# Per-sample channel mixing, GELU feed-forward and residual add

A Trainium2 kernel in raw Bass, and a series of changes to it. Each change is traced through the code, then its result is given.

The kernel works in two halves of eight 128-row tiles, with x held in acc as the running output. The GpSimd engine builds a block-diagonal wdiag from the chosen condition weights and adds b2 to acc. The tensor engine runs cond, first and second through four banks each of first_ps and second_ps, with first and second over 16 groups of 256 hidden columns per half. The scalar and vector engines split y, w1, w2 and h into float32r high and low parts, so each product in first and second becomes three matmuls, and the vector engine adds the results into acc. The sync queue streams weights and stores results, and counting semaphores order the queues against each other.

## The reference

~~~python
import numpy as np
import jax
import jax.numpy as jnp
def _softmax(x, axis=-1):
    return jax.nn.softmax(x, axis=axis)
def _gelu(x):
    return jax.nn.gelu(x, approximate=True)
def _silu(x):
    return jax.nn.silu(x)
def _sigmoid(x):
    return jax.nn.sigmoid(x)
def _layernorm(x, axis=-1, eps=1e-05):
    m = jnp.mean(x, axis=axis, keepdims=True)
    v = jnp.var(x, axis=axis, keepdims=True)
    return (x - m) / jnp.sqrt(v + eps)
def _scatter_add(tgt, idx, src, axis=0):
    return tgt.at[idx].add(src)
def _segment_sum(src, seg, n):
    return jax.ops.segment_sum(src, seg, n)
kernel_name = 'mk_adaln_ffn_d1_seqx_r4_7f282e'
def setup_inputs(seed: int=0):
    np.random.seed(seed)
    _w = jnp.asarray
    def _rec_inputs():
        import jax
        import jax.numpy as jnp
        _rk = jax.random.key(seed)
        x = -7.109e-05 + 0.9999 * jax.random.normal(jax.random.fold_in(_rk, 1), (32, 64, 1024), jnp.float32)
        _lenS = 64 - jax.random.randint(jax.random.fold_in(_rk, 7), (32,), 0, max(1, 64 // 4) + 1, jnp.int32)
        _lenS2 = 64 - jax.random.randint(jax.random.fold_in(_rk, 8), (32,), 0, max(1, 64 // 4) + 1, jnp.int32)
        itok_B_0_15 = jax.random.randint(jax.random.fold_in(_rk, 11), (32,), 0, 16, jnp.int32)
        return (x, itok_B_0_15)
    x, itok_B_0_15 = _rec_inputs()
    def _L0_cond_setup():
        import jax, jax.numpy as jnp
        import numpy as np
        B, C, T = (64, 64, 1024)
        S, D = (16, 64)
        key = jax.random.key(seed)
        k1, k2, k3 = jax.random.split(key, 3)
        x = jax.random.normal(k1, (B, C, T), dtype=jnp.float32)
        condition = jax.random.randint(k2, (B,), 0, S, dtype=jnp.int64)
        bound = float(np.sqrt(6.0 / C))
        weights = jax.random.uniform(k3, (S, C, D), dtype=jnp.float32, minval=-bound, maxval=bound)
        return {'x': x, 'condition': condition, 'weights': weights}
    _L0_cond_all = _L0_cond_setup()
    _L0_cond_in = {k: v for k, v in _L0_cond_all.items() if k in ('weights',)}
    del _L0_cond_all
    def _L0_ffn_setup():
        import jax, jax.numpy as jnp
        import numpy as np
        B, S, D, F = (4, 512, 1024, 4096)
        key = jax.random.key(seed)
        k = jax.random.split(key, 5)
        scale_in = 1.0 / np.sqrt(D)
        scale_out = 1.0 / np.sqrt(F)
        return {'input': jax.random.normal(k[0], (B, S, D), dtype=jnp.float32), 'inter_w': jax.random.normal(k[1], (D, F), dtype=jnp.float32) * scale_in, 'inter_b': jax.random.normal(k[2], (F,), dtype=jnp.float32) * 0.02, 'output_w': jax.random.normal(k[3], (F, D), dtype=jnp.float32) * scale_out, 'output_b': jax.random.normal(k[4], (D,), dtype=jnp.float32) * 0.02}
    _L0_ffn_all = _L0_ffn_setup()
    _L0_ffn_in = {k: v for k, v in _L0_ffn_all.items() if k in ('inter_w', 'inter_b', 'output_w', 'output_b')}
    del _L0_ffn_all
    return {'x': x, 'itok_B_0_15': itok_B_0_15, 'L0_cond_weights': _L0_cond_in['weights'], 'L0_ffn_inter_w': _L0_ffn_in['inter_w'], 'L0_ffn_inter_b': _L0_ffn_in['inter_b'], 'L0_ffn_output_w': _L0_ffn_in['output_w'], 'L0_ffn_output_b': _L0_ffn_in['output_b']}
def reference(x, itok_B_0_15, L0_cond_weights, L0_ffn_inter_w, L0_ffn_inter_b, L0_ffn_output_w, L0_ffn_output_b):
    import jax
    import jax.numpy as jnp
    def _L0_cond_ref(x, condition, weights):
        import jax, jax.numpy as jnp
        import numpy as np
        B, C, T = (64, 64, 1024)
        S, D = (16, 64)
        W = weights[condition]
        return jnp.einsum('bct,bcd->bdt', x, W)
    def _L0_ffn_ref(input, inter_w, inter_b, output_w, output_b):
        import jax, jax.numpy as jnp
        import numpy as np
        B, S, D, F = (4, 512, 1024, 4096)
        h = jax.nn.gelu(jnp.einsum('bsd,df->bsf', input, inter_w) + inter_b, approximate=True)
        out = jnp.einsum('bsf,fd->bsd', h, output_w) + output_b
        return out
    x = x + _L0_ffn_ref(_L0_cond_ref(x, itok_B_0_15, L0_cond_weights), L0_ffn_inter_w, L0_ffn_inter_b, L0_ffn_output_w, L0_ffn_output_b)
    return x
_drawn_inputs = setup_inputs
def setup_inputs(seed=0):
    import zlib
    import numpy as np
    out = dict(_drawn_inputs(seed))
    spreads = {}
    factors = {'L0_ffn_inter_b': 5.585, 'L0_ffn_output_b': 3.976}
    for name, (base, spread) in spreads.items():
        noise = np.random.default_rng([zlib.crc32(name.encode()), seed]).standard_normal(out[name].shape)
        drawn = base * np.exp(spread * noise) if base else spread * noise
        out[name] = jnp.asarray(drawn.astype(out[name].dtype))
    for name, factor in factors.items():
        out[name] = (out[name] * factor).astype(out[name].dtype)
    return out
~~~

## The kernel

This version passes the check below.

~~~python
from contextlib import ExitStack
import concourse.bass as bass
from concourse import mybir
F32 = mybir.dt.float32
F32R = mybir.dt.float32r
I32 = mybir.dt.int32
ALU = mybir.AluOpType
ACT = mybir.ActivationFunctionType
P = 128
BANK = 512
HALVES = 2
GROUP = 256
def build(nc, x, itok, cond_w, w1, b1, w2, b2, out):
    B, C, D = x.shape
    SETS = cond_w.shape[0]
    F = w1.shape[1]
    PER = P // C
    TILES = B // PER // HALVES
    CHUNKS = TILES * P // BANK
    CT = TILES // CHUNKS
    KB = D // P
    DH = D // BANK
    FB = GROUP // P
    NG = F // GROUP
    FT = CHUNKS * FB
    ST = TILES * DH
    CST = ST // CHUNKS
    RING = 4
    YB = BANK // P
    YC = CT * KB // YB
    YT = CHUNKS * YC
    assert PER == 2 and FT == 4 and CHUNKS == 2 and DH == 2 and FB == 2
    x_tok = x.rearrange("(h j s) c t -> h (s c) j t", h=HALVES, s=PER)
    out_tok = out.rearrange("(h j s) c t -> h (s c) j t", h=HALVES, s=PER)
    w1_v = w1.rearrange("(k p) f -> p k f", p=P)
    w2_v = w2.rearrange("(g b p) d -> g p b d", p=P, b=FB)
    with ExitStack() as ctx:
        def sb(name, shape, dt=F32):
            return ctx.enter_context(nc.sbuf_tensor(name, shape, dt))
        def sem(name):
            return ctx.enter_context(nc.semaphore(name))
        acc = sb("acc", [P, HALVES, TILES, D])
        cond_all = sb("cond_all", [P, SETS, C])
        wdiag = sb("wdiag", [P, TILES, P])
        y_hi = sb("y_hi", [P, KB, TILES * P], F32R)
        y_lo = sb("y_lo", [P, KB, TILES * P], F32R)
        w1_raw = sb("w1_raw", [P, KB, GROUP])
        w1_hi = sb("w1_hi", [P, KB, GROUP], F32R)
        w1_lo = sb("w1_lo", [P, KB, GROUP], F32R)
        w2_raw = sb("w2_raw", [P, FB, D])
        w2_hi = sb("w2_hi", [P, FB, D], F32R)
        w2_lo = sb("w2_lo", [P, FB, D], F32R)
        h_full = sb("h_full", [P, BANK])
        h_hi = sb("h_hi", [P, FB, TILES * P], F32R)
        h_lo = sb("h_lo", [P, FB, TILES * P], F32R)
        b2_all = sb("b2_all", [P, D])
        b1_rows = sb("b1_rows", [F // P, P])
        b1_col = sb("b1_col", [P, F // P])
        b1_now = sb("b1_now", [P, FB])
        ident = sb("ident", [F // P, F // P])
        itok_sb = sb("itok_sb", [1, B], I32)
        first_ps = ctx.enter_context(nc.psum_tensor("first_ps", [P, FT, BANK], F32))
        second_ps = ctx.enter_context(nc.psum_tensor("second_ps", [P, RING, BANK], F32))
        itok_in = sem("itok_in")
        cond_in = sem("cond_in")
        wdiag_set = sem("wdiag_set")
        wdiag_zero = sem("wdiag_zero")
        x_in = [[sem(f"x_in_{h}_{j}") for j in range(TILES)] for h in range(HALVES)]
        b1_in = sem("b1_in")
        b2_in = sem("b2_in")
        w1_start_in = [sem(f"w1_start_in_{b}") for b in range(FB)]
        w1_in = sem("w1_in")
        w2_in = sem("w2_in")
        ident_zero = sem("ident_zero")
        ident_made = sem("ident_made")
        b1_turned = sem("b1_turned")
        b1_ready = sem("b1_ready")
        b1_set = sem("b1_set")
        cond_done = sem("cond_done")
        y_hi_made = sem("y_hi_made")
        y_ready = sem("y_ready")
        bias_added = sem("bias_added")
        w1_hi_made = sem("w1_hi_made")
        w1_ready = sem("w1_ready")
        w2_hi_made = sem("w2_hi_made")
        w2_ready = sem("w2_ready")
        first_done = sem("first_done")
        gelu_done = sem("gelu_done")
        h_ready = sem("h_ready")
        second_done = sem("second_done")
        acc_added = sem("acc_added")
        out_done = sem("out_done")
        block = ctx.enter_context(nc.Block())
        def chunk(c):
            return slice(c * BANK, (c + 1) * BANK)
        def blk(b):
            return slice(b * P, (b + 1) * P)
        def y_bank(u):
            return (first_ps if u < YC else second_ps)[:, u % RING, :].rearrange("p (k t) -> p k t", k=YB)
        def y_of(part, u):
            j, q = divmod(u, KB // YB)
            return part[:, q * YB:(q + 1) * YB, blk(j)]
        @block.sync
        def _(sp):
            def load_x(h, j):
                sp.dma_start(acc[:, h, j, :], x_tok[h, :, j, :]).then_inc(x_in[h][j], 16)
            def load_w1(g, n):
                sp.wait_ge(w1_ready, n * FB)
                sp.dma_start(w1_raw[:], w1_v[:, :, bass.ds(g * GROUP, GROUP)]).then_inc(w1_in, 16)
            def load_w2(g, n):
                if not (isinstance(n, int) and n == 0):
                    sp.wait_ge(w2_ready, n * FB)
                sp.dma_start(w2_raw[:], w2_v[bass.ds(g, 1)].rearrange("o p b d -> p (o b) d")).then_inc(w2_in, 16)
            sp.dma_start(itok_sb[:], itok.rearrange("(o b) -> o b", o=1)).then_inc(itok_in, 16)
            for b in range(FB):
                for j in range(b * CT // FB, (b + 1) * CT // FB):
                    load_x(0, j)
                sp.dma_start(w1_raw[:, :, blk(b)], w1_v[:, :, blk(b)]).then_inc(w1_start_in[b], 16)
            for j in range(CT, TILES):
                load_x(0, j)
            load_w2(0, 0)
            sp.dma_start(b2_all[:], b2.partition_broadcast(P)).then_inc(b2_in, 16)
            load_w1(1, 1)
            for j in range(TILES):
                load_x(1, j)
            load_w2(1, 1)
            for h in range(HALVES):
                if h > 0:
                    load_w1(0, h * NG)
                    load_w2(0, h * NG)
                    for j in range(TILES):
                        sp.wait_ge(acc_added, (h * NG - 1) * ST + (j + 1) * DH)
                        sp.dma_start(out_tok[h - 1, :, j, :], acc[:, h - 1, j, :]).then_inc(out_done, 16)
                with sp.Fori(2 if h == 0 else 1, NG) as g:
                    load_w1(g, h * NG + g)
                    load_w2(g, h * NG + g)
            h = HALVES - 1
            for j in range(TILES):
                sp.wait_ge(acc_added, (HALVES * NG - 1) * ST + (j + 1) * DH)
                sp.dma_start(out_tok[h, :, j, :], acc[:, h, j, :]).then_inc(out_done, 16)
            sp.wait_ge(out_done, 16 * HALVES * TILES)
        @block.gpsimd
        def _(pool):
            nc.gpsimd.memset(wdiag[0:C, :, C:P], 0.0).then_inc(wdiag_zero, 1)
            nc.gpsimd.memset(wdiag[C:P, :, 0:C], 0.0).then_inc(wdiag_zero, 1)
            nc.gpsimd.memset(ident[:], 0.0).then_inc(ident_zero, 1)
            pool.wait_ge(ident_zero, 1)
            nc.gpsimd.affine_select(out=ident[:], in_=ident[:], compare_op=ALU.not_equal, fill=1.0, base=0,
                                    pattern=[[-1, F // P]], channel_multiplier=1).then_inc(ident_made, 1)
            def pick_cond(h):
                with pool.Fori(0, TILES) as j:
                    for s in range(PER):
                        which = pool.value_load(itok_sb[0:1, bass.ds((h * TILES + j) * PER + s, 1)],
                                                min_val=0, max_val=SETS - 1)
                        rows = slice(s * C, (s + 1) * C)
                        nc.gpsimd.tensor_copy(wdiag[rows, bass.ds(j, 1), rows],
                                              cond_all[rows, bass.ds(which, 1), :]).then_inc(wdiag_set, 1)
                pool.wait_ge(wdiag_set, (h + 1) * TILES * PER)
            pool.wait_ge(itok_in, 16)
            pool.wait_ge(cond_in, 32)
            pick_cond(0)
            pool.wait_ge(b2_in, 16)
            for h in range(HALVES):
                for c in range(CHUNKS):
                    pool.wait_ge(cond_done, h * YT + (c + 1) * YC)
                    if c == CHUNKS - 1 and h + 1 < HALVES:
                        pool.wait_ge(bias_added, h * TILES + c * CT)
                        pick_cond(h + 1)
                    for j in range(c * CT, (c + 1) * CT):
                        nc.gpsimd.tensor_tensor(acc[:, h, j, :], acc[:, h, j, :], b2_all[:],
                                                ALU.add).then_inc(bias_added, 1)
        @block.tensor
        def _(pe):
            def cond(h, c):
                if h > 0:
                    if c == 0:
                        pe.wait_ge(gelu_done, h * NG * FT)
                    else:
                        pe.wait_ge(acc_added, h * NG * ST)
                banks = first_ps if c == 0 else second_ps
                for j in range(c * CT, (c + 1) * CT):
                    pe.wait_ge(x_in[h][j], 16)
                    pe.wait_ge(wdiag_set, (h * TILES + j + 1) * PER)
                    for q in range(KB // YB):
                        u = j * KB // YB + q
                        if u % YC >= RING:
                            pe.wait_ge(y_ready, h * YT + u - RING + 1)
                        for k in range(YB):
                            last = nc.tensor.matmul(banks[:, u % RING, blk(k)], acc[:, h, j, blk(q * YB + k)],
                                                    wdiag[:, j, :], start=True, stop=True)
                        last.then_inc(cond_done, 1)
            def first(n, c, b):
                for k in range(KB):
                    for i, (w, y) in enumerate(((w1_hi, y_hi), (w1_hi, y_lo), (w1_lo, y_hi))):
                        last = nc.tensor.matmul(first_ps[:, c * FB + b, :], w[:, k, blk(b)], y[:, k, chunk(c)],
                                                start=(k == 0 and i == 0), stop=(k == KB - 1 and i == 2))
                last.then_inc(first_done, 1)
            def first_of_half(h):
                n = h * NG
                for c in range(CHUNKS):
                    for b in range(FB):
                        pe.wait_ge(y_ready, h * YT + (c + 1) * YC)
                        if c == 0:
                            pe.wait_ge(w1_ready, n * FB + b + 1)
                        elif n > 0:
                            pe.wait_ge(gelu_done, (n - 1) * FT + c * FB + b + 1)
                        first(n, c, b)
                        if c == 0 and b == 0:
                            cond(h, 1)
            def first_of_group(n):
                for c in range(CHUNKS):
                    for b in range(FB):
                        if c == 0:
                            pe.wait_ge(w1_ready, n * FB + b + 1)
                        pe.wait_ge(gelu_done, (n - 1) * FT + c * FB + b + 1)
                        first(n, c, b)
            def second(n):
                pe.wait_ge(w2_ready, (n + 1) * FB)
                for t in range(ST):
                    j, d = divmod(t, DH)
                    if t % CST == 0:
                        pe.wait_ge(h_ready, n * FT + (t // CST + 1) * FB)
                    if not (isinstance(n, int) and n == 0 and t < RING):
                        pe.wait_ge(acc_added, n * ST + t - RING + 1)
                    for b in range(FB):
                        for i, (a, w) in enumerate(((h_hi, w2_hi), (h_hi, w2_lo), (h_lo, w2_hi))):
                            last = nc.tensor.matmul(second_ps[:, t % RING, :], a[:, b, blk(j)], w[:, b, chunk(d)],
                                                    start=(b == 0 and i == 0), stop=(b == FB - 1 and i == 2))
                    last.then_inc(second_done, 1)
            pe.wait_ge(b1_in, 16)
            pe.wait_ge(ident_made, 1)
            nc.tensor.matmul(second_ps[:, 0, 0:F // P], b1_rows[:], ident[:], start=True, stop=True).then_inc(b1_turned, 1)
            pe.wait_ge(wdiag_zero, 2)
            cond(0, 0)
            pe.wait_ge(b1_ready, 1)
            for h in range(HALVES):
                first_of_half(h)
                first_n = h * NG
                if h == 0:
                    second(0)
                    first_of_group(1)
                    first_n = 1
                with pe.Fori(first_n, h * NG + NG - 1) as n:
                    second(n)
                    first_of_group(n + 1)
                if h + 1 < HALVES:
                    cond(h + 1, 0)
                second(h * NG + NG - 1)
        @block.scalar
        def _(act):
            def y_parts(h, units):
                if h > 0:
                    act.wait_ge(first_done, h * NG * FT)
                for u in units:
                    act.wait_ge(cond_done, h * YT + u + 1)
                    nc.scalar.activation(y_of(y_hi, u), y_bank(u), ACT.Copy).then_inc(y_hi_made, 1)
            def w1_part(n, b):
                if isinstance(n, int) and n == 0:
                    act.wait_ge(w1_start_in[b], 16)
                else:
                    if b == 0:
                        act.wait_ge(w1_in, n * 16)
                    act.wait_ge(first_done, n * FT - FB + b + 1)
                nc.scalar.activation(w1_hi[:, :, blk(b)], w1_raw[:, :, blk(b)], ACT.Copy).then_inc(w1_hi_made, 1)
            def w2_parts(n):
                act.wait_ge(w2_in, (n + 1) * 16)
                if not (isinstance(n, int) and n == 0):
                    act.wait_ge(second_done, n * ST)
                for b in range(FB):
                    nc.scalar.activation(w2_hi[:, b, :], w2_raw[:, b, :], ACT.Copy).then_inc(w2_hi_made, 1)
            def gelu(n, c, b):
                act.wait_ge(b1_set, n + 1)
                act.wait_ge(first_done, n * FT + c * FB + b + 1)
                if not (isinstance(n, int) and n == 0):
                    act.wait_ge(second_done, (n - 1) * ST + (c + 1) * CST)
                if not (isinstance(n, int) and n == 0 and c == 0 and b == 0):
                    act.wait_ge(h_ready, n * FT + c * FB + b)
                tile = first_ps[:, c * FB + b, :]
                bias = b1_now[:, b:b + 1]
                nc.scalar.activation(h_hi[:, b, chunk(c)], tile, ACT.Gelu_apprx_tanh, bias=bias)
                nc.scalar.activation(h_full[:], tile, ACT.Gelu_apprx_tanh, bias=bias).then_inc(gelu_done, 1)
            for s in range(PER):
                act.dma_start(cond_all[s * C:(s + 1) * C], cond_w.rearrange("s c d -> c s d")).then_inc(cond_in, 16)
            act.dma_start(b1_rows[:], b1.rearrange("(a p) -> a p", p=P)).then_inc(b1_in, 16)
            for h in range(HALVES):
                n = h * NG
                for b in range(FB):
                    y_parts(h, range(b * YC // FB, (b + 1) * YC // FB))
                    w1_part(n, b)
                gelu(n, 0, 0)
                y_parts(h, range(YC, YT))
                gelu(n, 0, 1)
                w2_parts(n)
                gelu(n, 1, 0)
                gelu(n, 1, 1)
                with act.Fori(1, NG) as g:
                    n = h * NG + g
                    for b in range(FB):
                        w1_part(n, b)
                    w2_parts(n)
                    for c in range(CHUNKS):
                        for b in range(FB):
                            gelu(n, c, b)
        @block.vector
        def _(dve):
            def y_parts(h, units):
                for u in units:
                    dve.wait_ge(y_hi_made, h * YT + u + 1)
                    nc.vector.tensor_tensor(y_of(y_lo, u), y_bank(u), y_of(y_hi, u).bitcast(F32),
                                            ALU.subtract).then_inc(y_ready, 1)
            def w1_part(n, b):
                dve.wait_ge(w1_hi_made, n * FB + b + 1)
                nc.vector.tensor_tensor(w1_lo[:, :, blk(b)], w1_raw[:, :, blk(b)], w1_hi[:, :, blk(b)].bitcast(F32),
                                        ALU.subtract).then_inc(w1_ready, 1)
            def w2_part(n, b):
                dve.wait_ge(w2_hi_made, n * FB + b + 1)
                nc.vector.tensor_tensor(w2_lo[:, b, :], w2_raw[:, b, :], w2_hi[:, b, :].bitcast(F32),
                                        ALU.subtract).then_inc(w2_ready, 1)
            def h_part(n, c, b):
                dve.wait_ge(gelu_done, n * FT + c * FB + b + 1)
                nc.vector.tensor_tensor(h_lo[:, b, chunk(c)], h_full[:], h_hi[:, b, chunk(c)].bitcast(F32),
                                        ALU.subtract).then_inc(h_ready, 1)
            def add(n, h, t):
                j, d = divmod(t, DH)
                dve.wait_ge(second_done, n * ST + t + 1)
                nc.vector.tensor_tensor(acc[:, h, j, chunk(d)], second_ps[:, t % RING, :], acc[:, h, j, chunk(d)],
                                        ALU.add).then_inc(acc_added, 1)
            def add_and_split(n, h):
                for t in range(ST):
                    add(n, h, t)
                    if t % RING == RING - 1 and t // RING < FB:
                        w1_part(n + 1, t // RING)
            def set_b1(g):
                nc.vector.tensor_copy(b1_now[:], b1_col[:, bass.ds(g * FB, FB)]).then_inc(b1_set, 1)
            dve.wait_ge(b1_turned, 1)
            nc.vector.tensor_copy(b1_col[:], second_ps[:, 0, 0:F // P]).then_inc(b1_ready, 1)
            for h in range(HALVES):
                n = h * NG
                if h == 0:
                    dve.wait_ge(b1_ready, 1)
                set_b1(0)
                for b in range(FB):
                    y_parts(h, range(b * YC // FB, (b + 1) * YC // FB))
                    if h == 0:
                        w1_part(0, b)
                if h > 0:
                    add_and_split(n - 1, h - 1)
                h_part(n, 0, 0)
                y_parts(h, range(YC, YT))
                h_part(n, 0, 1)
                w2_part(n, 0)
                w2_part(n, 1)
                h_part(n, 1, 0)
                h_part(n, 1, 1)
                dve.wait_ge(bias_added, (h + 1) * TILES)
                with dve.Fori(1, NG) as g:
                    n = h * NG + g
                    set_b1(g)
                    add_and_split(n - 1, h)
                    w2_part(n, 0)
                    h_part(n, 0, 0)
                    w2_part(n, 1)
                    h_part(n, 0, 1)
                    h_part(n, 1, 0)
                    h_part(n, 1, 1)
            for t in range(ST):
                add(HALVES * NG - 1, HALVES - 1, t)
_INS = ["x", "itok_B_0_15", "L0_cond_weights", "L0_ffn_inter_w", "L0_ffn_inter_b", "L0_ffn_output_w", "L0_ffn_output_b"]
def kernel(**inputs):
    import numpy as _np
    import concourse.bacc as _bacc
    from concourse import mybir as _mybir
    from concourse.bass_utils import run_bass_kernel_spmd as _run
    nc = _bacc.Bacc("TRN2", target_bir_lowering=False, num_devices=1)
    arrays, args = {}, []
    for name in _INS:
        a = _np.ascontiguousarray(inputs[name])
        arrays[f"in_{name}_dram"] = a
        args.append(nc.dram_tensor(f"in_{name}_dram", a.shape, _mybir.dt.from_np(a.dtype), kind="ExternalInput").ap())
    out = nc.dram_tensor("out_dram", arrays["in_x_dram"].shape, F32, kind="ExternalOutput").ap()
    build(nc, *args, out)
    r = _run(nc, [arrays], core_ids=[0])
    return r.results[0]["out_dram"]
~~~

## The check

Each version is built for the chip and then run in the instruction-level simulator with its race detector on. The run must end, and the outputs must be finite and agree with the reference within bounds. A version can fail by a data race (a PSUM bank conflict among them), a semaphore race, a deadlock, NaN or inf, wrong values, a read of memory that it has not written, or a refusal by the build. The simulator fills memory that was never written with NaN and refuses most reads of bytes that still belong to an earlier tile.

## Change 1, to the kernel above

~~~diff
--- before.py
+++ after.py
@@ -198,15 +198,15 @@
             def first_of_half(h):
                 n = h * NG
                 for c in range(CHUNKS):
+                    if c > 0:
+                        cond(h, c)
                     for b in range(FB):
-                        pe.wait_ge(y_ready, h * YT + (c + 1) * YC)
+                        pe.wait_ge(y_ready, h * YT + (c + 1) * KB)
                         if c == 0:
                             pe.wait_ge(w1_ready, n * FB + b + 1)
                         elif n > 0:
                             pe.wait_ge(gelu_done, (n - 1) * FT + c * FB + b + 1)
                         first(n, c, b)
-                        if c == 0 and b == 0:
-                            cond(h, 1)
             def first_of_group(n):
                 for c in range(CHUNKS):
                     for b in range(FB):
~~~

The change moves cond(h, 1) from between the first two calls of first to after both, and writes the y_ready threshold in first_of_half with KB in place of YC. Two things are to be checked: whether the new tensor-engine order still meets the order of y_parts, gelu and h_part on the other engines, and whether the new y_ready threshold covers every y_hi and y_lo block that first reads.

The tensor queue now runs `first` for (0, 0) and (0, 1), then `cond(h, c)` with c = 1, then (1, 0) and (1, 1). `first` for (0, 1) needs `w1_ready` at n * FB + 2, which the vector engine reaches in `w1_part(0, b)` or `add_and_split(n - 1, h - 1)`, both ahead of `h_part(n, 0, 0)`. The scalar engine passes `gelu(n, 0, 0)` on `first_done` n * FT + 1, then waits in `y_parts(h, range(YC, YT))` for `cond`. `gelu(n, 0, 1)` needs n * FT + 2, already counted by then. `h_part(n, 0, 0)` needs only the first gelu, so the vector engine reaches units 8 to 15 as `cond` needs. In the second half `cond` also needs `acc_added` at 256, given by the adds ahead of `h_part`. No queue waits on work behind its own wait.

KB is 1024 // 128 = 8, and YC is 4 * 8 // 4 = 8, so the thresholds stay 8 and 16, then 24 and 32. chunk(0) holds units 0 to 7 and chunk(1) units 8 to 15. `y_ready` rises once per unit, after `y_hi_made`, so each threshold covers every block read, and every bank read too.

Verdict: it passes the check.

Result: the version passed the check.

## Change 2, to the kernel above

~~~diff
--- before.py
+++ after.py
@@ -189,8 +189,10 @@
                             last = nc.tensor.matmul(banks[:, u % RING, blk(k)], acc[:, h, j, blk(q * YB + k)],
                                                     wdiag[:, j, :], start=True, stop=True)
                         last.then_inc(cond_done, 1)
-            def first(n, c, b):
+            def first(n, c, b, y_made=None):
                 for k in range(KB):
+                    if y_made is not None and k % YB == 0:
+                        pe.wait_ge(y_ready, y_made + k // YB + 1)
                     for i, (w, y) in enumerate(((w1_hi, y_hi), (w1_hi, y_lo), (w1_lo, y_hi))):
                         last = nc.tensor.matmul(first_ps[:, c * FB + b, :], w[:, k, blk(b)], y[:, k, chunk(c)],
                                                 start=(k == 0 and i == 0), stop=(k == KB - 1 and i == 2))
@@ -199,7 +201,6 @@
                 n = h * NG
                 for c in range(CHUNKS):
                     for b in range(FB):
-                        pe.wait_ge(y_ready, h * YT + (c + 1) * YC)
                         if c == 0:
                             pe.wait_ge(w1_ready, n * FB + b + 1)
                         elif n > 0:
~~~

The change gives first an optional y_made argument that makes it wait on y_ready every YB steps of k, and removes the y_ready wait from first_of_half. Two things are to be checked: whether each first_of_half matmul reads y_hi and y_lo only after they are written, and whether first overwrites a first_ps bank only after y_parts has read it.

`first_of_half` still calls `first(n, c, b)` with three arguments, so `y_made` is None and the new wait is never issued. Before `first(0, 0, 0)` the tensor queue has waited for `y_ready` at 4, in unit 7 of `cond(0, 0)`, and for `w1_ready` at 1. The scalar and vector engines both handle units 0 to 3, then `w1_part` for block 0, then units 4 to 7. So `w1_ready` at 1 proves units 0 to 3 only.

Unit u is tile u // 2, and k = 0 lies in q = 0. The first matmul reads `y[:, k, chunk(c)]`, the columns of tiles 0 to 3, which units 0, 2, 4 and 6 write. The scalar copy of unit 4 into `y_hi` stands behind `w1_part` on its queue, and no wait orders it before this read.

The same matmul writes bank 0 of `first_ps`, where `y_bank(4)` may still be unread by both engines. That is a second fault from the same missing wait; it is met second because a matmul reads its operands before its output lands.

Verdict: it fails with a data race.

Result: the version failed with a data race.

~~~text
RaceCondition: Single-core race (core 0)
READ(y_hi) without proper synchronization with prior op WRITE(y_hi) which is Activation instruction #9, but this READ is only synchronized with Activation instructions through #8.
Prior Instruction I-1715 : ACT Activation wait:S[cond_done]>=5 out=[dt.float32r@y_hi_set+256:[[8192, 128], [1024, 4], [1, 128]]] in=[dt.float32@first_ps_set:[[2048, 128], [1, 512]], 0, 1, 0] func=ActivationFunctionType.Copy  update:S[y_hi_made]++1
Current Instruction I-377 :  PE Matmult wait:S[w1_ready]>=1 out=[dt.float32@first_ps_set:[[2048, 128], [1, 512]]] in=[dt.float32r@y_hi_set:[[8192, 128], [1, 512]], dt.float32r@w1_hi_set:[[2048, 128], [1, 128]]] start_tensor_calc=True stop_tensor_calc=False tile_size=(128, 128) tile_position=(0, 0) 
~~~

## Change 3, to the kernel above

~~~diff
--- before.py
+++ after.py
@@ -9,6 +9,7 @@
 P = 128
 BANK = 512
 HALVES = 2
+WARM = 4
 GROUP = 256
 def build(nc, x, itok, cond_w, w1, b1, w2, b2, out):
     B, C, D = x.shape
@@ -58,6 +59,7 @@
         b1_col = sb("b1_col", [P, F // P])
         b1_now = sb("b1_now", [P, FB])
         ident = sb("ident", [F // P, F // P])
+        table_ahead = sb("table_ahead", [F // P, 1])
         itok_sb = sb("itok_sb", [1, B], I32)
         first_ps = ctx.enter_context(nc.psum_tensor("first_ps", [P, FT, BANK], F32))
         second_ps = ctx.enter_context(nc.psum_tensor("second_ps", [P, RING, BANK], F32))
@@ -111,7 +113,12 @@
                 if not (isinstance(n, int) and n == 0):
                     sp.wait_ge(w2_ready, n * FB)
                 sp.dma_start(w2_raw[:], w2_v[bass.ds(g, 1)].rearrange("o p b d -> p (o b) d")).then_inc(w2_in, 16)
+            def store(h, j, d0, d1):
+                cols = slice(d0 * BANK, d1 * BANK)
+                sp.wait_ge(acc_added, ((h + 1) * NG - 1) * ST + j * DH + d1)
+                sp.dma_start(out_tok[h, :, j, cols], acc[:, h, j, cols]).then_inc(out_done, 16)
             sp.dma_start(itok_sb[:], itok.rearrange("(o b) -> o b", o=1)).then_inc(itok_in, 16)
+            sp.dma_start(cond_all[0:C], cond_w.rearrange("s c d -> c s d")).then_inc(cond_in, 16)
             for b in range(FB):
                 for j in range(b * CT // FB, (b + 1) * CT // FB):
                     load_x(0, j)
@@ -129,16 +136,15 @@
                     load_w1(0, h * NG)
                     load_w2(0, h * NG)
                     for j in range(TILES):
-                        sp.wait_ge(acc_added, (h * NG - 1) * ST + (j + 1) * DH)
-                        sp.dma_start(out_tok[h - 1, :, j, :], acc[:, h - 1, j, :]).then_inc(out_done, 16)
+                        store(h - 1, j, 0, DH)
                 with sp.Fori(2 if h == 0 else 1, NG) as g:
                     load_w1(g, h * NG + g)
                     load_w2(g, h * NG + g)
-            h = HALVES - 1
-            for j in range(TILES):
-                sp.wait_ge(acc_added, (HALVES * NG - 1) * ST + (j + 1) * DH)
-                sp.dma_start(out_tok[h, :, j, :], acc[:, h, j, :]).then_inc(out_done, 16)
-            sp.wait_ge(out_done, 16 * HALVES * TILES)
+            for j in range(TILES - 1):
+                store(HALVES - 1, j, 0, DH)
+            for d in range(DH):
+                store(HALVES - 1, TILES - 1, d, d + 1)
+            sp.wait_ge(out_done, 16 * (HALVES * TILES - 1 + DH))
         @block.gpsimd
         def _(pool):
             nc.gpsimd.memset(wdiag[0:C, :, C:P], 0.0).then_inc(wdiag_zero, 1)
@@ -163,20 +169,15 @@
             for h in range(HALVES):
                 for c in range(CHUNKS):
                     pool.wait_ge(cond_done, h * YT + (c + 1) * YC)
-                    if c == CHUNKS - 1 and h + 1 < HALVES:
-                        pool.wait_ge(bias_added, h * TILES + c * CT)
-                        pick_cond(h + 1)
                     for j in range(c * CT, (c + 1) * CT):
                         nc.gpsimd.tensor_tensor(acc[:, h, j, :], acc[:, h, j, :], b2_all[:],
                                                 ALU.add).then_inc(bias_added, 1)
+                if h + 1 < HALVES:
+                    pool.wait_ge(bias_added, (h + 1) * TILES)
+                    pick_cond(h + 1)
         @block.tensor
         def _(pe):
             def cond(h, c):
-                if h > 0:
-                    if c == 0:
-                        pe.wait_ge(gelu_done, h * NG * FT)
-                    else:
-                        pe.wait_ge(acc_added, h * NG * ST)
                 banks = first_ps if c == 0 else second_ps
                 for j in range(c * CT, (c + 1) * CT):
                     pe.wait_ge(x_in[h][j], 16)
@@ -185,12 +186,18 @@
                         u = j * KB // YB + q
                         if u % YC >= RING:
                             pe.wait_ge(y_ready, h * YT + u - RING + 1)
+                        elif h > 0 and c == 0:
+                            pe.wait_ge(gelu_done, (h * NG - 1) * FT + u % YC + 1)
+                        elif h > 0:
+                            pe.wait_ge(acc_added, h * NG * ST - RING + u % YC + 1)
                         for k in range(YB):
                             last = nc.tensor.matmul(banks[:, u % RING, blk(k)], acc[:, h, j, blk(q * YB + k)],
                                                     wdiag[:, j, :], start=True, stop=True)
                         last.then_inc(cond_done, 1)
-            def first(n, c, b):
+            def first(n, c, b, y_made=None):
                 for k in range(KB):
+                    if y_made is not None and k % YB == 0:
+                        pe.wait_ge(y_ready, y_made + k // YB + 1)
                     for i, (w, y) in enumerate(((w1_hi, y_hi), (w1_hi, y_lo), (w1_lo, y_hi))):
                         last = nc.tensor.matmul(first_ps[:, c * FB + b, :], w[:, k, blk(b)], y[:, k, chunk(c)],
                                                 start=(k == 0 and i == 0), stop=(k == KB - 1 and i == 2))
@@ -199,12 +206,11 @@
                 n = h * NG
                 for c in range(CHUNKS):
                     for b in range(FB):
-                        pe.wait_ge(y_ready, h * YT + (c + 1) * YC)
                         if c == 0:
                             pe.wait_ge(w1_ready, n * FB + b + 1)
                         elif n > 0:
                             pe.wait_ge(gelu_done, (n - 1) * FT + c * FB + b + 1)
-                        first(n, c, b)
+                        first(n, c, b, h * YT + (c + 1) * YC - KB // YB)
                         if c == 0 and b == 0:
                             cond(h, 1)
             def first_of_group(n):
@@ -227,6 +233,9 @@
                             last = nc.tensor.matmul(second_ps[:, t % RING, :], a[:, b, blk(j)], w[:, b, chunk(d)],
                                                     start=(b == 0 and i == 0), stop=(b == FB - 1 and i == 2))
                     last.then_inc(second_done, 1)
+            pe.wait_ge(wdiag_zero, 2)
+            for _ in range(WARM):
+                nc.tensor.matmul(second_ps[0:C, 1, :], wdiag[0:C, 0, C:P], wdiag[0:C, :, C:P], start=True, stop=True)
             pe.wait_ge(b1_in, 16)
             pe.wait_ge(ident_made, 1)
             nc.tensor.matmul(second_ps[:, 0, 0:F // P], b1_rows[:], ident[:], start=True, stop=True).then_inc(b1_turned, 1)
~~~

The change adds warm-up matmuls and a sync-queue cond_all load, splits the last store, moves pick_cond after the bias adds, and makes the cond and first waits finer. Two things are to be checked: whether cond_in at 32 means every write to cond_all has landed, and whether each per-bank wait in cond covers the last reader of the bank it overwrites.

The sync queue now issues `sp.dma_start(cond_all[0:C], ...)` with 16 on `cond_in`. The scalar queue still runs `for s in range(PER):`, whose s = 0 copy also writes rows 0 to 63 of `cond_all` and whose s = 1 copy writes rows 64 to 127. That is three transfers and 48 counts. Neither queue waits before issuing, and the Trainium skill's DMA page says only a waited completion semaphore orders one transfer after another. The two writes of `cond_all[0:C]` therefore race.

Those two writes carry equal values, but the count is damaged as well: `pool.wait_ge(cond_in, 32)` can pass on 32 of the 48 counts with rows 64 to 127 not yet landed. That fault comes later, since the wait can pass that way only after both transfers to rows 0 to 63 have been issued.

In `cond` for h = 1, bank r of `first_ps` waits for `gelu_done` at 61 + r, the count of its last reader in group 15. Bank r of `second_ps` waits for `acc_added` at 253 + r, the add of t = 12 + r. Units past RING wait on `y_ready`. Those waits cover their banks.

Verdict: it fails with a data race.

Result: the version failed with a data race.

~~~text
RaceCondition: Single-core race (core 0)
WRITE(cond_all) without proper synchronization with prior op WRITE(cond_all) that updates cond_in to 16, but this WRITE only waited on cond_in >= 0. Both are SDMA packets (numbered per (queue, engine) ring, over the whole run, in the order their producers registered them): prior is packets on HWDGE queue of Activation (qActDynamicHW) engines 0,1,2,3,4,5,6,7,8,9,10,11,12,13,14,15 (#0 on engine 0); current is packets on HWDGE queue of SP (qSPDynamicHW) engines 0,1,2,3,4,5,6,7,8,9,10,11,12,13,14,15 (#1 on engine 0): different DMA queues, and nothing but a waited semaphore orders packets across qu [cut]
[cut]
~~~

## Change 4, to the kernel above

~~~diff
--- before.py
+++ after.py
@@ -58,6 +58,7 @@
         b1_col = sb("b1_col", [P, F // P])
         b1_now = sb("b1_now", [P, FB])
         ident = sb("ident", [F // P, F // P])
+        table_ahead = sb("table_ahead", [F // P, 1])
         itok_sb = sb("itok_sb", [1, B], I32)
         first_ps = ctx.enter_context(nc.psum_tensor("first_ps", [P, FT, BANK], F32))
         second_ps = ctx.enter_context(nc.psum_tensor("second_ps", [P, RING, BANK], F32))
@@ -111,7 +112,12 @@
                 if not (isinstance(n, int) and n == 0):
                     sp.wait_ge(w2_ready, n * FB)
                 sp.dma_start(w2_raw[:], w2_v[bass.ds(g, 1)].rearrange("o p b d -> p (o b) d")).then_inc(w2_in, 16)
+            def store(h, j, d0, d1):
+                cols = slice(d0 * BANK, d1 * BANK)
+                sp.wait_ge(acc_added, ((h + 1) * NG - 1) * ST + j * DH + d1)
+                sp.dma_start(out_tok[h, :, j, cols], acc[:, h, j, cols]).then_inc(out_done, 16)
             sp.dma_start(itok_sb[:], itok.rearrange("(o b) -> o b", o=1)).then_inc(itok_in, 16)
+            sp.dma_start(cond_all[0:C], cond_w.rearrange("s c d -> c s d")).then_inc(cond_in, 16)
             for b in range(FB):
                 for j in range(b * CT // FB, (b + 1) * CT // FB):
                     load_x(0, j)
@@ -129,16 +135,15 @@
                     load_w1(0, h * NG)
                     load_w2(0, h * NG)
                     for j in range(TILES):
-                        sp.wait_ge(acc_added, (h * NG - 1) * ST + (j + 1) * DH)
-                        sp.dma_start(out_tok[h - 1, :, j, :], acc[:, h - 1, j, :]).then_inc(out_done, 16)
+                        store(h - 1, j, 0, DH)
                 with sp.Fori(2 if h == 0 else 1, NG) as g:
                     load_w1(g, h * NG + g)
                     load_w2(g, h * NG + g)
-            h = HALVES - 1
-            for j in range(TILES):
-                sp.wait_ge(acc_added, (HALVES * NG - 1) * ST + (j + 1) * DH)
-                sp.dma_start(out_tok[h, :, j, :], acc[:, h, j, :]).then_inc(out_done, 16)
-            sp.wait_ge(out_done, 16 * HALVES * TILES)
+            for j in range(TILES - 1):
+                store(HALVES - 1, j, 0, DH)
+            for d in range(DH):
+                store(HALVES - 1, TILES - 1, d, d + 1)
+            sp.wait_ge(out_done, 16 * (HALVES * TILES - 1 + DH))
         @block.gpsimd
         def _(pool):
             nc.gpsimd.memset(wdiag[0:C, :, C:P], 0.0).then_inc(wdiag_zero, 1)
@@ -163,9 +168,6 @@
             for h in range(HALVES):
                 for c in range(CHUNKS):
                     pool.wait_ge(cond_done, h * YT + (c + 1) * YC)
-                    if c == CHUNKS - 1 and h + 1 < HALVES:
-                        pool.wait_ge(bias_added, h * TILES + c * CT)
-                        pick_cond(h + 1)
                     for j in range(c * CT, (c + 1) * CT):
                         nc.gpsimd.tensor_tensor(acc[:, h, j, :], acc[:, h, j, :], b2_all[:],
                                                 ALU.add).then_inc(bias_added, 1)
@@ -185,12 +187,18 @@
                         u = j * KB // YB + q
                         if u % YC >= RING:
                             pe.wait_ge(y_ready, h * YT + u - RING + 1)
+                        elif h > 0 and c == 0:
+                            pe.wait_ge(gelu_done, (h * NG - 1) * FT + u % YC + 1)
+                        elif h > 0:
+                            pe.wait_ge(acc_added, h * NG * ST - RING + u % YC + 1)
                         for k in range(YB):
                             last = nc.tensor.matmul(banks[:, u % RING, blk(k)], acc[:, h, j, blk(q * YB + k)],
                                                     wdiag[:, j, :], start=True, stop=True)
                         last.then_inc(cond_done, 1)
-            def first(n, c, b):
+            def first(n, c, b, y_made=None):
                 for k in range(KB):
+                    if y_made is not None and k % YB == 0:
+                        pe.wait_ge(y_ready, y_made + k // YB + 1)
                     for i, (w, y) in enumerate(((w1_hi, y_hi), (w1_hi, y_lo), (w1_lo, y_hi))):
                         last = nc.tensor.matmul(first_ps[:, c * FB + b, :], w[:, k, blk(b)], y[:, k, chunk(c)],
                                                 start=(k == 0 and i == 0), stop=(k == KB - 1 and i == 2))
@@ -199,12 +207,11 @@
                 n = h * NG
                 for c in range(CHUNKS):
                     for b in range(FB):
-                        pe.wait_ge(y_ready, h * YT + (c + 1) * YC)
                         if c == 0:
                             pe.wait_ge(w1_ready, n * FB + b + 1)
                         elif n > 0:
                             pe.wait_ge(gelu_done, (n - 1) * FT + c * FB + b + 1)
-                        first(n, c, b)
+                        first(n, c, b, h * YT + (c + 1) * YC - KB // YB)
                         if c == 0 and b == 0:
                             cond(h, 1)
             def first_of_group(n):
@@ -279,14 +286,16 @@
                 bias = b1_now[:, b:b + 1]
                 nc.scalar.activation(h_hi[:, b, chunk(c)], tile, ACT.Gelu_apprx_tanh, bias=bias)
                 nc.scalar.activation(h_full[:], tile, ACT.Gelu_apprx_tanh, bias=bias).then_inc(gelu_done, 1)
-            for s in range(PER):
-                act.dma_start(cond_all[s * C:(s + 1) * C], cond_w.rearrange("s c d -> c s d")).then_inc(cond_in, 16)
+            act.dma_start(cond_all[C:P], cond_w.rearrange("s c d -> c s d")).then_inc(cond_in, 16)
             act.dma_start(b1_rows[:], b1.rearrange("(a p) -> a p", p=P)).then_inc(b1_in, 16)
+            act.wait_ge(ident_made, 1)
+            nc.scalar.activation(table_ahead[:], ident[:, 0:1], ACT.Gelu_apprx_tanh)
             for h in range(HALVES):
                 n = h * NG
-                for b in range(FB):
-                    y_parts(h, range(b * YC // FB, (b + 1) * YC // FB))
-                    w1_part(n, b)
+                y_parts(h, range(0, YT // TILES))
+                w1_part(n, 0)
+                y_parts(h, range(YT // TILES, YC))
+                w1_part(n, 1)
                 gelu(n, 0, 0)
                 y_parts(h, range(YC, YT))
                 gelu(n, 0, 1)
@@ -339,11 +348,13 @@
                 if h == 0:
                     dve.wait_ge(b1_ready, 1)
                 set_b1(0)
-                for b in range(FB):
-                    y_parts(h, range(b * YC // FB, (b + 1) * YC // FB))
-                    if h == 0:
-                        w1_part(0, b)
-                if h > 0:
+                y_parts(h, range(0, YT // TILES))
+                if h == 0:
+                    w1_part(0, 0)
+                y_parts(h, range(YT // TILES, YC))
+                if h == 0:
+                    w1_part(0, 1)
+                else:
                     add_and_split(n - 1, h - 1)
                 h_part(n, 0, 0)
                 y_parts(h, range(YC, YT))
~~~

The change splits the cond_all load over two queues, preloads the Gelu table, reorders y_parts and w1_part, makes waits finer, splits the last store, and removes pick_cond from the bias loop. Two things are to be checked: whether first's y_made waits cover the y_hi and y_lo blocks read, and whether wdiag and wdiag_set reach what cond needs in each half.

`first` gets y_made = h * 16 + (c + 1) * 8 - 2. For h = 0 and c = 0 it waits for `y_ready` at 7 before k = 0 and at 8 before k = 4. Steps k = 0 to 3 read units 0, 2, 4 and 6, and steps 4 to 7 read the odd units up to 7. For c = 1 the waits are 15 and 16. Every block read is covered.

`wdiag_set` rises only in `pick_cond`, by 8 trips of 2 copies, and the only call left is `pick_cond(0)`, so it stops at 16. `cond` waits for (h * TILES + j + 1) * PER. That tops out at 16 in the first half and starts at 18 in the second.

The tensor queue reaches `cond(h + 1, 0)` ahead of the 16th `second` and parks at 18. GpSimd, with its eight adds done, parks on `cond_done` at 24, which stands at 16. The scalar engine needs `cond_done` at 17 and the vector engine `y_hi_made` at 17. `acc_added` stays at 240, so the sync queue's `store` waits on 242. No queue can raise `wdiag_set` again.

Verdict: it deadlocks.

Result: the version deadlocked.

~~~text
DeadlockException: Deadlock detected!
simulate(): machine quiescent with 27 timeline(s) still parked — deadlock:
  core 0 I-104: parked on SemWait { wait: SyncWait { sync_type: semaphore, id: 143, ant_name: Some("acc_added"), wait_mode: sem_ge_imm, wait_value: Some(242), wait_reg: None }, receive_overhead_ns: 0 }
  core 0 I-1789: parked on SemWait { wait: SyncWait { sync_type: semaphore, id: 131, ant_name: Some("cond_done"), wait_mode: sem_ge_imm, wait_value: Some(17), wait_reg: None }, receive_overhead_ns: 8 }
  core 0 I-1791: parked on DeviceAcquire { device: Engine { engine: Activation, component: WAIT_STAGE }, role: OTHER, parts: DeviceParts { mask: 65535, mode: 0 } }
  core 0 I-1793: parked on DeviceAcquire { device: Engine { engine: Activation, component: WAIT_STAGE }, role: OTHER, parts: DeviceParts { mask: 65535, mode: 0 } }
[cut]
~~~
